# A change to a kernel

A Trainium2 kernel in Tile for eight cores. Each change is traced through the code before it is run; then its result is given, and at the end why.

## The inputs

From the reference program:

~~~python
kernel_name = 'mk_adaln_attn_ffn_d1_seqx_r8_3b5f33'
~~~

The reference program's inputs, by name, type and shape, before any split over the cores:

~~~text
x: bfloat16 [32, 128, 128]
cond_512: bfloat16 [32, 64]
L0_cond_weight: bfloat16 [128, 128]
L0_cond_bias: bfloat16 [128]
L0_cond_affine_w: bfloat16 [128, 64]
L0_cond_affine_b: bfloat16 [128]
L0_attn_Wq: bfloat16 [128, 1024]
L0_attn_Wk: bfloat16 [128, 256]
L0_attn_Wv: bfloat16 [128, 256]
L0_attn_Wpost: bfloat16 [1024, 128]
L0_cond2_k_aff_w: bfloat16 [128, 64]
L0_cond2_k_aff_b: bfloat16 [128]
L0_cond2_k_w: bfloat16 [128, 128]
L0_cond2_k_b: bfloat16 [128]
L0_cond2_o_aff_w: bfloat16 [128, 64]
L0_cond2_o_aff_b: bfloat16 [128]
L0_cond2_o_w: bfloat16 [128, 128]
L0_cond2_o_b: bfloat16 [128]
L0_ffn_gate_w: bfloat16 [8, 128]
L0_ffn_W1: bfloat16 [8, 128, 128]
L0_ffn_b1: bfloat16 [8, 128]
L0_ffn_W2: bfloat16 [8, 128, 128]
L0_ffn_b2: bfloat16 [8, 128]
~~~

## The kernel

This version passes the check below.

~~~python
import math
from concourse import mybir, bass
from concourse.masks import make_identity
from concourse.replica_groups import get_cc_xor_peer_info
dt = mybir.dt
ALU = mybir.AluOpType
AF = mybir.ActivationFunctionType
BF = dt.bfloat16
F32 = dt.float32
FR = dt.float32r
C1 = 25.0
C2 = 64.0
LO, HI = 1e-30, 1e30
def input_shard_spec():
    s = ("core_a", "core_b", "hbm")
    return {"x": (s, None, None), "cond_512": (s, None)}
def kernel(tc, ins, outs):
    nc = tc.nc
    out = outs[0]
    qs = [slice(128 * q, 128 * q + 128) for q in range(4)]
    hv = [slice(0, 256), slice(256, 512)]
    with tc.sbuf_pool(name="sb", bufs=1) as sb, tc.sbuf_pool(name="wk", bufs=3) as wk, \
         tc.psum_pool(name="p1", bufs=4) as p1, tc.psum_pool(name="p2", bufs=4) as p2:
        ET = mybir.EngineType
        def bank(d=F32, n=512):
            return p1.tile([128, n], d, name="b1", tag="b1")
        def bank2(d=F32, n=512):
            return p2.tile([128, n], d, name="b2", tag="b2")
        def spin(n):
            dmy = bank2()
            for _ in range(n):
                nc.tensor.matmul(dmy[:], lhsT=warm[:, 0:128], rhs=warm[:], start=True, stop=True)
        condb = sb.tile([128, 4, 64], BF, name="condb")
        aw = sb.tile([128, 3, 64], BF, name="aw")
        wnat = sb.tile([128, 3, 128], BF, name="wnat")
        xnat = sb.tile([128, 4, 128], BF, name="xnat")
        vcb = sb.tile([128, 2], BF, name="vcb")
        vec = sb.tile([20, 128], BF, name="vec")
        b2n = sb.tile([8, 128], BF, name="b2n")
        wqn = sb.tile([128, 1024], BF, name="wqn")
        wkn = sb.tile([128, 256], BF, name="wkn")
        wvn = sb.tile([128, 256], BF, name="wvn")
        wq = sb.tile([128, 2, 4, 2, 64], FR, name="wq")
        wkk = sb.tile([128, 256], FR, name="wkk")
        wv = sb.tile([128, 256], FR, name="wv")
        wp = sb.tile([128, 8, 128], BF, name="wp")
        w1 = sb.tile([128, 8, 128], BF, name="w1")
        w1r = sb.tile([128, 8, 128], FR, name="w1r")
        w2 = sb.tile([128, 8, 128], BF, name="w2")
        ident = sb.tile([128, 3, 128], BF, name="ident")
        def loads():
            xv = ins["x"][:, :, :].rearrange("b t c -> t b c")
            nc.sync.dma_start(out=aw[:, 0, :], in_=ins["L0_cond_affine_w"][:, :])
            nc.scalar.dma_start(out=condb[:], in_=ins["cond_512"][:, :].partition_broadcast(128))
            nc.sync.dma_start(out=vcb[:, 0:1], in_=ins["L0_cond_affine_b"][:].unsqueeze(1))
            nc.scalar.dma_start(out=wnat[:, 0, :], in_=ins["L0_cond_weight"][:, :])
            nc.sync.dma_start(out=xnat[:, 0:2, :], in_=xv[:, 0:2, :])
            nc.scalar.dma_start(out=xnat[:, 2:4, :], in_=xv[:, 2:4, :])
            nc.sync.dma_start(out=vcb[:, 1:2], in_=ins["L0_cond_bias"][:].unsqueeze(1))
            make_identity(nc, ident[:, 0, :])
            nc.gpsimd.dma_start(out=wkn[:], in_=ins["L0_attn_Wk"][:, :])
            nc.sync.dma_start(out=wqn[:], in_=ins["L0_attn_Wq"][:, :])
            nc.gpsimd.dma_start(out=wvn[:], in_=ins["L0_attn_Wv"][:, :])
            nc.sync.dma_start(out=aw[:, 1, :], in_=ins["L0_cond2_k_aff_w"][:, :])
            nc.sync.dma_start(out=aw[:, 2, :], in_=ins["L0_cond2_o_aff_w"][:, :])
            nc.sync.dma_start(out=wnat[:, 1, :], in_=ins["L0_cond2_k_w"][:, :])
            nc.sync.dma_start(out=wnat[:, 2, :], in_=ins["L0_cond2_o_w"][:, :])
            for i, n in enumerate(["L0_cond2_k_aff_b", "L0_cond2_o_aff_b", "L0_cond2_k_b", "L0_cond2_o_b"]):
                nc.sync.dma_start(out=vec[i:i + 1, :], in_=ins[n][:].unsqueeze(0))
            nc.sync.dma_start(out=vec[4:12, :], in_=ins["L0_ffn_b1"][:, :])
            nc.sync.dma_start(out=vec[12:20, :], in_=ins["L0_ffn_gate_w"][:, :])
            nc.sync.dma_start(out=wp[:], in_=ins["L0_attn_Wpost"][:, :].rearrange("(n k) o -> k n o", k=128))
            nc.sync.dma_start(out=w1[:], in_=ins["L0_ffn_W1"][:, :, :].rearrange("e h f -> h e f"))
            nc.sync.dma_start(out=w2[:], in_=ins["L0_ffn_W2"][:, :, :].rearrange("e h f -> h e f"))
            nc.sync.dma_start(out=b2n[:], in_=ins["L0_ffn_b2"][:, :])
        onesf = sb.tile([128, 2], FR, name="onesf")
        cst = sb.tile([128, 4], F32, name="cst")
        warm = sb.tile([128, 512], BF, name="warm")
        mh = sb.tile([128, 12], F32, name="mh")
        idx = ident[:].rearrange("p a b -> p (a b)")
        identr = sb.tile([128, 2, 128], FR, name="identr")
        idr = identr[:].rearrange("p a b -> p (a b)")
        blk = sb.tile([128, 128], FR, name="blk")
        blkh = sb.tile([128, 16], F32, name="blkh")
        ex32 = sb.tile([128, 32], F32, name="ex32")
        expd = sb.tile([128, 4, 128], FR, name="expd")
        selz = sb.tile([128, 9, 32], BF, name="selz")
        zsum = sb.tile([128, 128], FR, name="zsum")
        oh = sb.tile([128, 8, 128], BF, name="oh")
        prd = [sb.tile([128, 4, 64], F32, name="prd%d" % i) for i in range(3)]
        sr = [sb.tile([128, 4], F32, name="sr%d" % i) for i in range(3)]
        def tr(dst, src, n=128):
            nc.tensor.transpose(dst, src, ident[0:n, 0, 0:n])
        st = sb.tile([128, 3, 4], F32, name="st")
        st2 = sb.tile([128, 3, 4], FR, name="st2")
        vt = sb.tile([128, 20], F32, name="vt")
        vc = sb.tile([128, 2], F32, name="vc")
        def style_a(i):
            nc.vector.tensor_tensor(prd[i][:], condb[:], aw[:, i, :].unsqueeze(1).to_broadcast([128, 4, 64]),
                                    op=ALU.mult)
            nc.vector.reduce_sum(out=sr[i][:], in_=prd[i][:], axis=mybir.AxisListType.X)
        def style_b(i, bias, eng):
            eng.tensor_scalar(st[:, i, :], sr[i][:], 0.125 if i == 0 else 1.0, bias, op0=ALU.mult, op1=ALU.add)
            eng.tensor_tensor(st2[:, i, :], st[:, i, :], st[:, i, :], op=ALU.mult)
        dm = sb.tile([128, 3, 4], F32, name="dm")
        xT = sb.tile([128, 4, 128], F32, name="xT")
        xs = [sb.tile([128, 2, 128], FR, name="xs%d" % i) for i in range(2)]
        y = sb.tile([128, 512], FR, name="y")
        xy = sb.tile([128, 512], FR, name="xy")
        kt = [sb.tile([128, 512], BF, name="kt%d" % i) for i in range(2)]
        qt = [[sb.tile([128, 512], BF, name="qt%d%d" % (p, w)) for w in range(4)] for p in range(2)]
        qtp = [sb.tile([128, 4, 512], BF, name="qtp%d" % p) for p in range(2)]
        va = sb.tile([128, 4, 4, 64], BF, name="va")
        oneb = sb.tile([128, 2], BF, name="oneb")
        wT0 = sb.tile([128, 128], FR, name="wT0")
        w2T = sb.tile([128, 3, 128], FR, name="w2T")
        wTf = sb.tile([128, 2, 128], F32, name="wTf")
        wb = sb.tile([128, 2, 4, 128], FR, name="wb")
        gT = sb.tile([128, 8], FR, name="gT")
        wqnv = wqn[:].rearrange("c (p g w e) -> c p g w e", p=2, g=2, w=4)
        ve = sb.tile([128, 12], F32, name="ve")
        yf = [sb.tile([128, 256], F32, name="yf%d" % i) for i in range(2)]
        if True:
            with tc.manual_schedule(engines={ET.PE, ET.DVE, ET.Activation, ET.Pool}):
                nc.vector.memset(warm[:], 0.5)
                nc.vector.memset(mh[:], -0.5)
                nc.vector.memset(onesf[:].bitcast(F32), 1.0)
                nc.vector.memset(cst[:, 1:2], -C1)
                nc.vector.memset(cst[:, 2:3], -C2)
                loads()
                nc.gpsimd.memset(oneb[:], 1.0)
                nc.gpsimd.tensor_copy(ident[:, 1, :], ident[:, 0, :])
                nc.gpsimd.tensor_copy(ident[:, 2, :], ident[:, 0, :])
                nc.gpsimd.tensor_copy(identr[:], ident[:, 0:2, :])
                nc.gpsimd.memset(expd[:].bitcast(F32), 0.0)
                nc.gpsimd.memset(selz[:], 0.0)
                nc.gpsimd.memset(zsum[:].bitcast(F32), 0.0)
                spin(6)
                nc.vector.reduce_sum(out=blkh[:], in_=ident[:, 0, :].rearrange("p (h d) -> p h d", d=8),
                                     axis=mybir.AxisListType.X)
                nc.vector.reduce_sum(out=ex32[:], in_=ident[:, 0, :].rearrange("p (q h) -> p h q", h=32),
                                     axis=mybir.AxisListType.X)
                style_a(0)
                nc.vector.tensor_copy(vc[:, 0:1], vcb[:, 0:1])
                style_b(0, vc[:, 0:1], nc.vector)
                pw = bank(BF, 1024)
                tr(pw[:, 0:128], wnat[:, 0, :])
                nc.scalar.activation(w2T[:, 0, :], pw[:, 0:128], AF.Square)
                pd = bank()
                spin(1)
                nc.tensor.matmul(pd[:, 0:4], lhsT=w2T[:, 0, :], rhs=st2[:, 0, :], start=True, stop=True)
                px = [bank(BF, 1024), bank(BF, 1024)]
                for b in range(4):
                    tr(px[b // 2][:, 128 * (b % 2):128 * (b % 2) + 128], xnat[:, b, :])
                nc.scalar.copy(wT0[:], pw[:, 0:128])
                pxv = [px[i][:, 0:256].rearrange("p (b t) -> p b t", b=2) for i in range(2)]
                nc.vector.tensor_scalar(ve[:, 0:4], pd[:, 0:4], 1e-8, None, op0=ALU.add)
                nc.vector.tensor_tensor(xs[0][:], pxv[0], st[:, 0, 0:2].unsqueeze(2).to_broadcast([128, 2, 128]),
                                        op=ALU.mult)
                nc.vector.tensor_copy(vc[:, 1:2], vcb[:, 1:2])
                nc.gpsimd.tensor_tensor(dm[:, 0, :], ve[:, 0:4], mh[:, 0:4], op=ALU.pow)
                for b in range(2):
                    nc.scalar.activation(xs[1][:, b, :], pxv[1][:, b, :], AF.Copy, scale=st[:, 0, 2 + b:3 + b])
                py = [bank(), bank()]
                for i in range(2):
                    nc.tensor.matmul(py[i][:, 0:256], lhsT=wT0[:], rhs=xs[i][:].rearrange("p b t -> p (b t)"),
                                     start=True, stop=True)
                spin(6)
                pw2 = bank2(BF, 1024)
                for i in range(2):
                    tr(pw2[:, qs[i]], wnat[:, i + 1, :])
                nc.gpsimd.tensor_copy(wkk[:], wkn[:])
                for g2 in range(2):
                    nc.gpsimd.tensor_copy(wq[:, 0, :, g2, :], wqnv[:, 0, g2, :, :])
                nc.gpsimd.tensor_copy(wv[:], wvn[:])
                for g2 in range(2):
                    nc.gpsimd.tensor_copy(wq[:, 1, :, g2, :], wqnv[:, 1, g2, :, :])
                for i in range(2):
                    for b in range(2):
                        bb = 2 * i + b
                        if i == 0:
                            nc.scalar.activation(yf[i][:, qs[b]], py[i][:, qs[b]], AF.Identity, bias=vc[:, 1:2],
                                                 scale=dm[:, 0, bb:bb + 1])
                        else:
                            nc.vector.tensor_scalar(yf[i][:, qs[b]], py[i][:, qs[b]], dm[:, 0, bb:bb + 1],
                                                    vc[:, 1:2], op0=ALU.mult, op1=ALU.add)
                nc.scalar.copy(xT[:, 0:2, :].rearrange("p b t -> p (b t)"), px[0][:, 0:256])
                nc.scalar.copy(xT[:, 2:4, :].rearrange("p b t -> p (b t)"), px[1][:, 0:256])
                nc.scalar.copy(wTf[:].rearrange("p a b -> p (a b)"), pw2[:, 0:256])
                nc.scalar.activation(w2T[:, 1:3, :].rearrange("p a b -> p (a b)"), pw2[:, 0:256], AF.Square)
                for i in (1, 0):
                    nc.vector.tensor_scalar(y[:, hv[i]], yf[i][:], -256.0, 256.0, op0=ALU.max, op1=ALU.min)
                style_a(1)
                nc.gpsimd.tensor_tensor(xy[:], xT[:].rearrange("p b t -> p (b t)"), y[:], op=ALU.add)
                def qk(lh, dst, act, two):
                    pk = (bank, bank2)[two]()
                    nc.tensor.matmul(pk[:], lhsT=lh, rhs=y[:], start=True, stop=True)
                    if act:
                        nc.scalar.copy(dst, pk[:])
                    else:
                        nc.vector.tensor_copy(dst, pk[:])
                def qchunk(p, w, act, two):
                    qk(wq[:, p, w].rearrange("c g e -> c (g e)"), qtp[p][:, w, :], act, two)
                qk(wkk[:, 0:128], kt[0][:], True, False)
                for w in range(4):
                    qchunk(0, w, w % 2 == 1, w % 2 == 0)
                for i in range(2):
                    pv = (bank, bank2)[i]()
                    for b in range(2):
                        nc.tensor.matmul(pv[:, 256 * b:256 * b + 256], lhsT=y[:, qs[2 * i + b]], rhs=wv[:],
                                         start=True, stop=True)
                    (nc.vector.tensor_copy if i else nc.scalar.copy)(
                        va[:, 2 * i:2 * i + 2], pv[:].rearrange("t (b g e) -> t b g e", b=2, g=4))
                nc.gpsimd.tensor_copy(blk[:].rearrange("p (h d) -> p h d", d=8),
                                      blkh[:].unsqueeze(2).to_broadcast([128, 16, 8]))
                for q in range(4):
                    qr = slice(32 * q, 32 * q + 32)
                    nc.gpsimd.tensor_copy(expd[qr, q, :].rearrange("p (h d) -> p h d", d=8),
                                          ex32[qr, 0:16].unsqueeze(2).to_broadcast([32, 16, 8]))
                nc.gpsimd.tensor_copy(selz[:, :, 0:16], idx[:, 0:128:8].unsqueeze(1).to_broadcast([128, 9, 16]))
                for r in range(1, 8):
                    nc.gpsimd.tensor_copy(selz[:, r, 16:32], idx[:, 128 - 8 * r:256 - 8 * r:8])
                for q in range(4):
                    qr = slice(32 * q, 32 * q + 32)
                    nc.gpsimd.tensor_tensor(zsum[qr, qr].rearrange("p (g h) -> p g h", g=2),
                                            ex32[qr, 0:16].unsqueeze(1).to_broadcast([32, 2, 16]),
                                            ex32[qr, 16:32].unsqueeze(1).to_broadcast([32, 2, 16]), op=ALU.add)
                nc.gpsimd.tensor_copy(oh[:], ident[:, 0, 0:8].unsqueeze(2).to_broadcast([128, 8, 128]))
        x1 = sb.tile([128, 512], FR, name="x1")
        rzall = sb.tile([128, 8, 8], F32, name="rzall")
        rza = [rzall[:, u, :] for u in range(8)]
        good = sb.tile([128, 640], BF, name="good")
        gall = sb.tile([128, 1], BF, name="gall")
        flag = sb.tile([1, 1], dt.int32, name="flag")
        ml = [sb.tile([128, 512], FR, name="ml%d" % i) for i in range(2)]
        def modlin_half(src, i, k):
            for b in range(2):
                bb = 2 * k + b
                ps = bank()[:, 0:128]
                nc.tensor.matmul(ps, lhsT=wb[:, i, bb, :], rhs=src[:, qs[b]], start=True, stop=True)
                s, c = dm[:, i + 1, bb:bb + 1], vt[:, 2 + i:3 + i]
                if b == 0:
                    nc.scalar.activation(ml[i][:, qs[bb]], ps, AF.Identity, bias=c, scale=s)
                else:
                    nc.vector.tensor_scalar(ml[i][:, qs[bb]], ps, s, c, op0=ALU.mult, op1=ALU.add)
        def modlin(srcs, i):
            for k in range(2):
                modlin_half(srcs[k], i, k)
            return ml[i]
        if True:
            def pb_(u):
                return u // 2 % 2, u // 4 * 2 + u % 2
            def S_(u):
                p, b = pb_(u)
                E = wk.tile([128, 2, 4, 128], BF, name="E")
                for g2 in range(2):
                    ps = bank()
                    rs = slice(64 * g2, 64 * g2 + 64)
                    nc.tensor.matmul(ps[:], lhsT=kt[p][rs, qs[b]], rhs=qtp[p][rs, :, qs[b]], start=True, stop=True)
                    nc.scalar.activation(E[:, g2].rearrange("t w s -> t (w s)"), ps[:], AF.Exp,
                                         bias=cst[:, 1:2], scale=0.125)
                return E
            def V_(u, E, po, pt):
                p, b = pb_(u)
                for _ in range((2, 2, 0, 0, 0, 0, 0, 0)[u]):
                    nc.tensor.matmul(po[:], lhsT=warm[:, 0:128], rhs=warm[:], start=True, stop=True)
                zs = pt[:, 256:264]
                for g2 in range(2):
                    for w in range(4):
                        c = 4 * g2 + w
                        nc.tensor.matmul(po[:, 64 * c:64 * c + 64], lhsT=E[:, g2, w, :],
                                         rhs=va[:, b, 2 * p + g2, :], start=True, stop=True)
                        nc.tensor.matmul(zs[:, c:c + 1], lhsT=E[:, g2, w, :], rhs=oneb[:, 0:1], start=True, stop=True)
            def R_(u, po, pt):
                rz = rza[u]
                nc.vector.reciprocal(rz[:], pt[:, 256:264])
                A = wk.tile([128, 512], BF, name="A")
                nc.vector.tensor_tensor(A[:].rearrange("s (c e) -> s c e", c=8),
                                        po[:].rearrange("s (c e) -> s c e", c=8),
                                        rz[:].unsqueeze(2).to_broadcast([128, 8, 64]), op=ALU.mult)
                return A
            def T_(u, A, pt):
                for w in range(4):
                    tr(pt[:, 64 * w:64 * w + 64].bitcast(BF), A[:, qs[w]])
            def C_(u, pt):
                AT = wk.tile([128, 4, 128], BF, name="AT")
                nc.vector.tensor_copy(AT[:].rearrange("c w s -> c (w s)"), pt[:, 0:256].bitcast(BF))
                return AT
            def X_(i):
                nc.tensor.matmul(pp[:, hv[i]], lhsT=idr[:, 0:128], rhs=xy[:, hv[i]], start=True, stop=False)
            def P_(u, AT):
                p, b = pb_(u)
                for w in range(4):
                    nc.tensor.matmul(pp[:, qs[b]], lhsT=wp[:, 4 * p + w, :], rhs=AT[:, w, :],
                                     start=False, stop=(u in (3, 7) and w == 3))
            def styles2():
                pvt = bank2(BF, 1024)
                tr(pvt[:, 0:20], vec[:], 20)
                nc.vector.tensor_copy(vt[:], pvt[:, 0:20])
                nc.vector.tensor_copy(gT[:], pvt[:, 12:20])
                style_a(2)
                for i in (1, 2):
                    style_b(i, vt[:, i - 1:i], nc.gpsimd)
            def demod2():
                pd2 = bank2()
                for i in (1, 2):
                    nc.tensor.matmul(pd2[:, 4 * i:4 * i + 4], lhsT=w2T[:, i, :], rhs=st2[:, i, :], start=True, stop=True)
                nc.vector.tensor_scalar(ve[:, 4:12], pd2[:, 4:12], 1e-8, None, op0=ALU.add)
                nc.gpsimd.tensor_tensor(dm[:, 1:3, :].rearrange("p a b -> p (a b)"), ve[:, 4:12], mh[:, 4:12], op=ALU.pow)
                for i in range(2):
                    nc.gpsimd.tensor_tensor(wb[:, i], wTf[:, i, :].unsqueeze(1).to_broadcast([128, 4, 128]),
                                            st[:, i + 1, :].unsqueeze(2).to_broadcast([128, 4, 128]), op=ALU.mult)
                for i in range(2):
                    nc.gpsimd.tensor_copy(w1r[:, 4 * i:4 * i + 4, :], w1[:, 4 * i:4 * i + 4, :])
            with tc.manual_schedule(engines={ET.PE, ET.DVE, ET.Activation}):
                E_, po_, pt_, A_, AT_ = {}, {}, {}, {}, {}
                pp = bank()
                E_[0] = S_(0)
                qk(wkk[:, 128:256], kt[1][:], False, True)
                qchunk(1, 0, False, True)
                E_[1] = S_(1)
                qchunk(1, 1, False, True)
                for u in range(8):
                    if 1 < u < 7:
                        E_[u + 1] = S_(u + 1)
                    po_[u], pt_[u] = bank2(), bank2()
                    if u > 1:
                        T_(u - 2, A_[u - 2], pt_[u])
                    V_(u, E_[u], po_[u], pt_[u])
                    A_[u] = R_(u, po_[u], pt_[u])
                    if u > 1:
                        AT_[u - 2] = C_(u - 2, pt_[u])
                    if u > 2:
                        if u == 7:
                            X_(1)
                        P_(u - 3, AT_[u - 3])
                        if u == 6:
                            nc.scalar.copy(x1[:, hv[0]], pp[:, hv[0]])
                    if u == 0:
                        qchunk(1, 2, True, True)
                        qchunk(1, 3, True, True)
                    if u == 1:
                        E_[2] = S_(2)
                        X_(0)
                        styles2()
                    if u == 3:
                        demod2()
                for u in (6, 7):
                    pt_[u + 2] = bank2()
                    T_(u, A_[u], pt_[u + 2])
                    AT_[u] = C_(u, pt_[u + 2])
                P_(5, AT_[5])
                modlin_half(x1[:, hv[0]], 0, 0)
                P_(6, AT_[6])
                P_(7, AT_[7])
                nc.scalar.copy(x1[:, hv[1]], pp[:, hv[1]])
                spin(1)
                modlin_half(x1[:, hv[1]], 0, 1)
        if True:
            def safe_attention():
                AX = mybir.AxisListType.X
                with tc.For_i(0, 512, 128) as b0:
                    bs_ = bass.ds(b0, 128)
                    pb = bank()[:, 0:128]
                    vb = wk.tile([128, 4, 64], BF, name="vb", bufs=1)
                    nc.vector.tensor_copy(vb[:], va[:].rearrange("t b g e -> t (b g e)")[:, bass.ds(b0 * 2, 256)]
                                          .rearrange("t (g e) -> t g e", g=4))
                    for p in range(2):
                        qb = wk.tile([128, 4, 128], BF, name="qb", bufs=1)
                        kb = wk.tile([128, 128], BF, name="kb", bufs=1)
                        nc.gpsimd.tensor_copy(qb[:], qtp[p][:, :, bs_])
                        nc.gpsimd.tensor_copy(kb[:], kt[p][:, bs_])
                        A = wk.tile([128, 512], BF, name="A")
                        for g2 in range(2):
                            rs = slice(64 * g2, 64 * g2 + 64)
                            ps = bank()
                            for w in range(4):
                                nc.tensor.matmul(ps[:, qs[w]], lhsT=qb[rs, w, :], rhs=kb[rs, :],
                                                 start=True, stop=True)
                            nm = wk.tile([128, 4], F32, name="nm")
                            nc.vector.tensor_reduce(out=nm[:], in_=ps[:].rearrange("s (w t) -> s w t", w=4), axis=AX,
                                                    op=ALU.max)
                            nc.vector.tensor_scalar(nm[:], nm[:], -0.125, None, op0=ALU.mult)
                            Es = wk.tile([128, 4, 128], F32, name="Es", bufs=1)
                            for w in range(4):
                                nc.scalar.activation(Es[:, w, :], ps[:, qs[w]], AF.Exp, bias=nm[:, w:w + 1],
                                                     scale=0.125)
                            zr = wk.tile([128, 4], F32, name="zr")
                            nc.vector.reduce_sum(out=zr[:], in_=Es[:], axis=AX)
                            nc.vector.reciprocal(zr[:], zr[:])
                            En = wk.tile([128, 4, 128], BF, name="En", bufs=1)
                            nc.vector.tensor_tensor(En[:], Es[:], zr[:].unsqueeze(2).to_broadcast([128, 4, 128]),
                                                    op=ALU.mult)
                            pe = bank2(BF, 1024)
                            for w in range(4):
                                tr(pe[:, qs[w]], En[:, w, :])
                            ET_ = wk.tile([128, 4, 128], BF, name="ET", bufs=1)
                            nc.vector.tensor_copy(ET_[:].rearrange("t w s -> t (w s)"), pe[:, 0:512])
                            po = bank2()
                            for w in range(4):
                                nc.tensor.matmul(po[:, 64 * w:64 * w + 64], lhsT=ET_[:, w, :],
                                                 rhs=vb[:, 2 * p + g2, :], start=True, stop=True)
                            nc.vector.tensor_copy(A[:, hv[g2]], po[:, 0:256])
                        pt = bank2()
                        T_(0, A, pt)
                        AT = C_(0, pt)
                        for w in range(4):
                            nc.tensor.matmul(pb, lhsT=wp[:, 4 * p + w, :], rhs=AT[:, w, :],
                                             start=(p == 0 and w == 0), stop=(p == 1 and w == 3))
                    nc.vector.tensor_tensor(x1[:, bs_], pb, xy[:, bs_], op=ALU.add)
                modlin([x1[:, hv[0]], x1[:, hv[1]]], 0)
                mx, za, rk, d = [sb.tile([128, 512], F32, name="sf%d" % k) for k in range(4)]
                nc.vector.memset(mx[:], -3.0e38)
                nc.vector.memset(us[:], 0.0)
                nc.vector.memset(za[:], 0.0)
                def score(r0):
                    pr = bank2()
                    idb = wk.tile([128, 128], FR, name="idb")
                    nc.gpsimd.tensor_copy(idb[:], idr[:, bass.ds(r0, 128)])
                    nc.tensor.matmul(pr[:], lhsT=idb[:], rhs=kx[:], start=True, stop=True)
                    nc.scalar.copy(rk[:], pr[:])
                    pd_ = wk.tile([128, 512], FR, name="pr")
                    nc.vector.tensor_tensor(pd_[:], rk[:], kx[:], op=ALU.mult)
                    sc = bank()
                    nc.tensor.matmul(sc[:], lhsT=blk[:], rhs=pd_[:], start=True, stop=True)
                    return sc
                with tc.For_i(0, 128, 8) as r0:
                    sc = score(r0)
                    nc.vector.tensor_tensor(mx[:], sc[:], mx[:], op=ALU.max)
                with tc.For_i(0, 128, 8) as r0:
                    sc = score(r0)
                    nc.vector.tensor_tensor(d[:], sc[:], mx[:], op=ALU.subtract)
                    nc.scalar.activation(d[:], d[:], AF.Exp, scale=isq8)
                    nc.vector.tensor_tensor(za[:], za[:], d[:], op=ALU.add)
                    nc.vector.tensor_tensor(d[:], d[:], rk[:], op=ALU.mult)
                    nc.vector.tensor_tensor(us[:], us[:], d[:], op=ALU.add)
                nc.vector.reciprocal(za[:], za[:])
                nc.vector.tensor_tensor(us[:], us[:], za[:], op=ALU.mult)
                nc.vector.memset(zh[:].bitcast(F32), 0.5)
            kx = ml[0]
            KR = [sb.tile([128, 512], BF, name="KR%d" % r) for r in range(9)]
            nc.gpsimd.tensor_copy(KR[0][:], kx[:])
            pu = bank()
            pz = bank()[:, 0:128]
            isq8 = 1.0 / math.sqrt(8.0)
            def zacc(r, first, last):
                for q in range(4):
                    nc.tensor.matmul(pz[32 * q:32 * q + 32, :], lhsT=selz[:, r, :], rhs=Er_[r][:, qs[q]],
                                     start=first, stop=last, tile_position=(0, 32 * q))
            rot_, sp_, pr_, Er_, Ta_, Tb_ = {}, {}, {}, {}, {}, {}
            def rot(r):
                rot_[r] = bank2()
                nc.tensor.matmul(rot_[r][:], lhsT=idr[:, 8 * r:8 * r + 128], rhs=kx[:], start=True, stop=True)
            def prod(r):
                pr_[r] = wk.tile([128, 512], FR, name="pr")
                if r == 0:
                    nc.scalar.activation(pr_[r][:], kx[:], AF.Square)
                else:
                    nc.vector.tensor_tensor(pr_[r][:], rot_[r][:], kx[:], op=ALU.mult)
            def krot(r):
                nc.scalar.copy(KR[r][:], rot_[r][:])
            def scores(r):
                sp_[r] = bank()
                nc.tensor.matmul(sp_[r][:], lhsT=blk[:], rhs=pr_[r][:], start=True, stop=True)
            def expo(r):
                Er_[r] = wk.tile([128, 512], BF, name="Er", bufs=6)
                nc.scalar.activation(Er_[r][:], sp_[r][:], AF.Exp, bias=cst[:, 2:3], scale=isq8)
            def prodv(r):
                if r == 0:
                    Ta_[0] = wk.tile([128, 512], FR, name="T0")
                    nc.gpsimd.tensor_tensor(Ta_[0][:], Er_[0][:], kx[:], op=ALU.mult)
                    return
                Ta_[r] = wk.tile([128, 512], BF, name="Ta")
                nc.vector.tensor_tensor(Ta_[r][:], KR[r][:], Er_[r][:], op=ALU.mult)
                if r < 8:
                    Tb_[r] = wk.tile([128, 512], BF, name="Tb", bufs=4)
                    (nc.gpsimd if r in PB else nc.vector).tensor_tensor(Tb_[r][:], KR[0][:], Er_[r][:], op=ALU.mult)
            def outa(r, first=False, last=False):
                nc.tensor.matmul(pu[:], lhsT=(idr if r == 0 else idx)[:, 0:128], rhs=Ta_[r][:], start=first, stop=last)
            def outb(r):
                nc.tensor.matmul(pu[:], lhsT=idx[:, 128 - 8 * r:256 - 8 * r], rhs=Tb_[r][:], start=False, stop=False)
            PB = (2, 4, 6)
            ZG = {2: (1, 0), 4: (2, 3), 6: (4, 5), 8: (6, 7, 8)}
            with tc.manual_schedule(engines={ET.PE, ET.DVE, ET.Activation}):
                rot(1)
                prod(0)
                prod(1)
                rot(2)
                krot(1)
                scores(0)
                prod(2)
                rot(3)
                expo(0)
                prodv(0)
                prod(3)
                scores(1)
                rot(4)
                rzf = rzall[:].rearrange("p u c -> p (u c)")
                nc.gpsimd.tensor_scalar(good[:, 0:64], rzf, LO, None, op0=ALU.is_gt)
                nc.gpsimd.tensor_scalar(good[:, 64:128], rzf, HI, None, op0=ALU.is_lt)
                nc.gpsimd.tensor_scalar(good[:, 128:640], Er_[0][:], HI, None, op0=ALU.is_le)
                expo(1)
                scores(2)
                krot(2)
                for r in range(1, 9):
                    prodv(r)
                    if r + 3 < 9:
                        prod(r + 3)
                    if r < 8:
                        expo(r + 1)
                        if r + 2 < 9:
                            krot(r + 2)
                            scores(r + 2)
                        if r + 4 < 9:
                            rot(r + 4)
                    for k in ZG.get(r, ()):
                        zacc(k, k == 1, k == 8)
                    if r - 1 in PB:
                        outb(r - 1)
                    outa(r, first=(r == 1), last=(r == 8))
                    if r < 8 and r not in PB:
                        outb(r)
                    if r == 4:
                        outa(0)
                    if r == 5:
                        pg = bank2()
                        for k in range(5):
                            nc.tensor.matmul(pg[:, 0:1], lhsT=good[:, 128 * k:128 * k + 128], rhs=oneb[:, 0:1],
                                             start=(k == 0), stop=(k == 4))
                        nc.vector.tensor_scalar(gall[:], pg[:, 0:1], 639.5, None, op0=ALU.is_gt)
                    if r == 6:
                        pg = bank2()
                        nc.tensor.matmul(pg[0:1, 0:1], lhsT=gall[:], rhs=oneb[:, 0:1], start=True, stop=True)
                        nc.vector.tensor_scalar(flag[:], pg[0:1, 0:1], 127.5, None, op0=ALU.is_lt)
            fv = nc.values_load(flag[0:1, 0:1], min_val=0, max_val=1,
                                skip_runtime_bounds_check_because="the flag is the result of a comparison, 0 or 1")
            us = sb.tile([128, 512], F32, name="us")
            zh = sb.tile([128, 128], FR, name="zh")
            with tc.manual_schedule(engines={ET.PE, ET.DVE, ET.Activation}):
                nc.scalar.copy(us[:], pu[:])
                nc.vector.tensor_copy(zh[:], pz)
            with tc.If(fv > 0, preferred_fallthrough_block=False):
                safe_attention()
            z2 = sb.tile([128, 128], FR, name="z2")
            pzs = bank()
            with tc.manual_schedule(engines={ET.PE, ET.DVE, ET.Activation}):
                nc.tensor.matmul(pzs[:, 0:128], lhsT=zsum[:], rhs=zh[:], start=True, stop=True)
                spin(3)
                with nc.allow_low_precision("fp32r"):
                    nc.vector.reciprocal(z2[:], pzs[:, 0:128])
            a2 = [sb.tile([128, 256], FR, name="a2%d" % i) for i in range(2)]
            for i in range(2):
                pzb = bank2()
                for q in range(2):
                    nc.tensor.matmul(pzb[:, qs[q]], lhsT=expd[:, 2 * i + q, :], rhs=z2[:], start=True, stop=True)
                nc.vector.tensor_tensor(a2[i][:], pzb[:, 0:256], us[:, hv[i]], op=ALU.mult)
            spin(2)
            x2 = modlin([a2[0][:], a2[1][:]], 1)
            spin(2)
            if True:
                h = [sb.tile([128, 2, 512], BF, name="h%d" % k) for k in range(4)]
                hs = [[sb.tile([128, 2, 256], BF, name="hs%d%d" % (i, k)) for k in range(4)] for i in range(2)]
                m8 = sb.tile([128, 4, 8], F32, name="m8")
                lg = sb.tile([128, 4, 8], F32, name="lg")
                rep = sb.tile([128, 4, 8], F32, name="rep")
                el = sb.tile([128, 4, 8], F32, name="el")
                sums = sb.tile([128, 4], F32, name="sums")
                rs_ = sb.tile([128, 4], F32, name="rs_")
                tv = sb.tile([128, 4, 8], F32, name="tv")
                mask = sb.tile([128, 4, 8], FR, name="mask")
                cnt = sb.tile([8, 1], F32, name="cnt")
                call = sb.tile([8, 8, 1], F32, name="call")
                tot = sb.tile([8, 1], F32, name="tot")
                kc = sb.tile([8, 1], F32, name="kc")
                comb = sb.tile([128, 4, 8], BF, name="comb")
                cT = sb.tile([128, 512], BF, name="cT")
                nc.gpsimd.memset(cT[:], 0.0)
                nc.gpsimd.memset(tv[:], 3.0e38)
                bc_ = {}
                def comb_(i, k):
                    bc = bc_[i, k] = bank() if (i, k) in ((0, 0), (0, 1), (1, 1), (1, 2)) else bank2()
                    for d in range(2):
                        nc.tensor.matmul(bc[:, hv[d]], lhsT=oh[:, 2 * k + d, :], rhs=cT[:, hv[i]],
                                         start=True, stop=True)
                    bcv = bc[:].rearrange("f (d t) -> f d t", d=2)
                    if k == 1:
                        bs = wk.tile([128, 2, 256], BF, name="bs")
                        nc.scalar.copy(bs[:], bcv)
                        nc.gpsimd.tensor_tensor(hs[i][k][:], bs[:], h[k][:, :, hv[i]], op=ALU.mult)
                    else:
                        nc.vector.tensor_tensor(hs[i][k][:], bcv, h[k][:, :, hv[i]], op=ALU.mult)
                def zrelu(e, between=None):
                    zz = bank2()
                    nc.tensor.matmul(zz[:], lhsT=w1r[:, e, :], rhs=x2[:], start=True, stop=True)
                    if between:
                        between()
                    nc.scalar.activation(h[e // 2][:, e % 2], zz[:], AF.Relu, bias=vt[:, 4 + e:5 + e])
                with tc.manual_schedule(engines={ET.PE, ET.DVE, ET.Activation}):
                    pf = [bank()[:, 0:256].rearrange("p (j c) -> p j c", j=2) for i in range(2)]
                    x1v = x1[:].rearrange("c (i p j) -> c i j p", i=2, j=2)
                    pl = bank()[:, 0:32].rearrange("p (b e) -> p b e", b=4)
                    for b in range(4):
                        nc.tensor.matmul(pl[:, b, :], lhsT=x2[:, qs[b]], rhs=gT[:], start=True, stop=True)
                    nc.vector.tensor_copy(lg[:], pl)
                    for b in range(4):
                        nc.vector.max(out=m8[:, b, :], in_=lg[:, b, :])
                    nc.vector.tensor_copy(tv[:, :, 0:2], m8[:, :, 0:2])
                    for b in range(4):
                        nc.vector.match_replace(out=rep[:, b, :], in_to_replace=tv[:, b, :], in_values=lg[:, b, :],
                                                imm_value=-3.0e38)
                    nc.vector.tensor_scalar(mask[:], rep[:], -3.0e38, None, op0=ALU.is_equal)
                    nc.vector.tensor_tensor(el[:], lg[:], m8[:, :, 0:1].to_broadcast([128, 4, 8]), op=ALU.subtract)
                    zrelu(0)
                    zrelu(1)
                    nc.scalar.activation(el[:], el[:], AF.Exp)
                    zrelu(2)
                    zrelu(3)
                    for i in range(2):
                        for j in range(2):
                            nc.tensor.matmul(pf[i][:, j, :], lhsT=x1v[:, i, j], rhs=idr[:, 0:128],
                                             start=(j == 0), stop=False)
                    pc = bank()
                    for b in range(4):
                        nc.tensor.matmul(pc[0:8, 0:2], lhsT=mask[:, b, :], rhs=onesf[:],
                                         start=(b == 0), stop=(b == 3))
                    nc.vector.tensor_copy(cnt[:], pc[0:8, 0:1])
                    nc.vector.reduce_sum(out=sums[:], in_=el[:], axis=mybir.AxisListType.X)
                    nc.vector.reciprocal(rs_[:], sums[:])
                    nc.vector.tensor_tensor(el[:], el[:], mask[:], op=ALU.mult)
                    nc.vector.tensor_tensor(comb[:], el[:], rs_[:].unsqueeze(2).to_broadcast([128, 4, 8]), op=ALU.mult)
                    with tc.collective(replica_groups=[list(range(8))], shared_outs=[call[:]], sems=1) as cc:
                        (rsem,) = cc.sems
                        inc = cc.remote_dma_broadcast_einops(call[:], cnt[:], remote_sem=rsem, repeat="R p f -> S p R f")
                        cc.wait_inc(rsem, inc, acquire=[call[:]])
                    zrelu(4)
                    zrelu(5)
                    pct = bank(BF, 1024)[0:8, 0:512]
                    for b in range(4):
                        tr(pct[:, qs[b]], comb[:, b, :])
                    nc.vector.reduce_sum(out=tot[:], in_=call[:].rearrange("p r f -> p (r f)"), axis=mybir.AxisListType.X)
                    nc.vector.tensor_scalar(kc[:], tot[:], 640.5, None, op0=ALU.is_le)
                    nc.vector.tensor_scalar(cT[0:8, :], pct, kc[:], None, op0=ALU.mult)
                    zrelu(6)
                    zrelu(7, lambda: (comb_(0, 0), comb_(0, 1)))
                cTv = cT[0:8, :].rearrange("e (i p j) -> e i j p", i=2, j=2)
                of = [sb.tile([128, 2, 128], BF, name="of%d" % i) for i in range(2)]
                def fin(i, k):
                    for e in (2 * k, 2 * k + 1):
                        hv_ = hs[i][k][:, e % 2].rearrange("f (p j) -> f j p", j=2)
                        for j in range(2):
                            nc.tensor.matmul(pf[i][:, j, :], lhsT=hv_[:, j], rhs=w2[:, e, :],
                                             start=False, stop=(e == 7 and j == 1))
                def bias2(i):
                    for j in range(2):
                        nc.tensor.matmul(pf[i][:, j, :], lhsT=cTv[:, i, j], rhs=b2n[:], start=False, stop=False)
                def evac_of(i):
                    nc.scalar.copy(of[i][:].rearrange("p j c -> p (j c)"), pf[i].rearrange("p j c -> p (j c)"))
                def ffn_half(i):
                    if i == 0:
                        comb_(0, 2)
                        bias2(0)
                        comb_(1, 0)
                        fin(0, 0)
                        comb_(0, 3)
                        comb_(1, 1)
                        fin(0, 2)
                        comb_(1, 2)
                        fin(0, 1)
                        comb_(1, 3)
                        fin(0, 3)
                    else:
                        bias2(1)
                        for k in (0, 1, 2, 3):
                            fin(1, k)
                    evac_of(i)
            every = [sb.tile([128, 8, 256], BF, name="every%d" % i) for i in range(2)]
            ov = out[:, :, :].rearrange("b t c -> (b t c)").rearrange("(r i p f) -> i p r f", r=8, i=2, p=128)
            mm_engines = {ET.PE, ET.DVE, ET.Activation}
            with tc.manual_schedule(engines=mm_engines):
                ffn_half(0)
                ffn_half(1)
            with tc.collective(replica_groups=[list(range(8))], shared_outs=[e_[:] for e_ in every], sems=4) as cc:
                ofv = [of[i][:].rearrange("p j c -> p (j c)") for i in range(2)]
                for arm in tc.SwitchCoreId([ET.Pool, ET.SP, ET.Activation]):
                    rank = arm.logical % 8
                    peers = {r: get_cc_xor_peer_info(arm.logical - rank + r, r, node_id_4=arm.node_id_4)
                             for r in range(1, 8)}
                    if rank:
                        pi = peers[rank]
                        for i in range(2):
                            cc.remote_dma(every[i][:, rank, :], ofv[i], remote_sem=cc.sems[2 * i + rank // 4],
                                          pid=pi.peer_pid, routing_id=pi.peer_routing_id,
                                          dma_engine_mask=pi.peer_dma_mask)
                    else:
                        cc.wait_entry_barrier(synchronizes=[e_[:] for e_ in every])
                        for i in range(2):
                            eng = (nc.sync, nc.scalar)[i]
                            eng.dma_start(out=ov[i, :, 0, :], in_=ofv[i])
                            for k, rr in enumerate((range(1, 4), range(4, 8))):
                                cc.wait_inc(cc.sems[2 * i + k],
                                            sum(bin(peers[r].peer_dma_mask).count("1") for r in rr),
                                            acquire=[every[i][:, rr[0]:rr[-1] + 1, :]])
                                (eng if k else nc.sync).dma_start(out=ov[i, :, rr[0]:rr[-1] + 1, :],
                                                                  in_=every[i][:, rr[0]:rr[-1] + 1, :])
~~~

## The check

Each version is built for the chip and then run in the instruction-level simulator with its race detector on. The run must end, and the outputs must be finite and agree with the reference within bounds. A version can fail by a data race, a semaphore race, a deadlock, NaN or inf, wrong values, a read of memory that it has not written, or a refusal by the build. The simulator fills memory that was never written with NaN and refuses most reads of bytes that still belong to an earlier tile. Tile gives a tile its slot at its first write; tiles of one tag take their slots in the order in which the code first writes them, while other ready work may be reordered; a deadlock over slots is found when the kernel is built.

## Change 1, to the kernel above

~~~diff
--- before.py
+++ after.py
@@ -436,7 +436,7 @@
                     nc.vector.tensor_tensor(us[:], us[:], d[:], op=ALU.add)
                 nc.vector.reciprocal(za[:], za[:])
                 nc.vector.tensor_tensor(us[:], us[:], za[:], op=ALU.mult)
-                nc.vector.memset(zh[:].bitcast(F32), 0.5)
+                nc.vector.memset(z2[:].bitcast(F32), 1.0)
             kx = ml[0]
             KR = [sb.tile([128, 512], BF, name="KR%d" % r) for r in range(9)]
             nc.gpsimd.tensor_copy(KR[0][:], kx[:])
@@ -536,18 +536,17 @@
                                 skip_runtime_bounds_check_because="the flag is the result of a comparison, 0 or 1")
             us = sb.tile([128, 512], F32, name="us")
             zh = sb.tile([128, 128], FR, name="zh")
+            z2 = sb.tile([128, 128], FR, name="z2")
+            pzs = bank()
             with tc.manual_schedule(engines={ET.PE, ET.DVE, ET.Activation}):
                 nc.scalar.copy(us[:], pu[:])
                 nc.vector.tensor_copy(zh[:], pz)
+                nc.tensor.matmul(pzs[:, 0:128], lhsT=zsum[:], rhs=zh[:], start=True, stop=True)
+                with nc.allow_low_precision("fp32r"):
+                    nc.vector.reciprocal(z2[:], pzs[:, 0:128])
             with tc.If(fv > 0, preferred_fallthrough_block=False):
                 safe_attention()
-            z2 = sb.tile([128, 128], FR, name="z2")
-            pzs = bank()
-            with tc.manual_schedule(engines={ET.PE, ET.DVE, ET.Activation}):
-                nc.tensor.matmul(pzs[:, 0:128], lhsT=zsum[:], rhs=zh[:], start=True, stop=True)
-                spin(3)
-                with nc.allow_low_precision("fp32r"):
-                    nc.vector.reciprocal(z2[:], pzs[:, 0:128])
+            spin(4)
             a2 = [sb.tile([128, 256], FR, name="a2%d" % i) for i in range(2)]
             for i in range(2):
                 pzb = bank2()
~~~

### Trace

1. Hunks in order. (a) In `safe_attention`, the memset of `zh` to 0.5 becomes a memset of `z2` to 1.0. (b) Before the `tc.If`, `z2` (SBUF, [128,128], float32r) and `pzs` (tag `b1`, pool `p1`) are created. The `zsum` matmul and the reciprocal join the block that copies `pu` to `us` and `pz` to `zh`. (c) After the `tc.If`, the old creation, matmul, `spin(3)` and reciprocal go, and a bare `spin(4)` (tag `b2`) comes in.

2. Name binding for hunk (a). Does `z2` exist when `safe_attention` is traced? The function is a closure called at `safe_attention()` inside the If, and `z2 = sb.tile(...)` now stands above it. The name resolves to the same tile that `rhs=z2[:]` reads later. `us` is also bound before the call, as before.

3. Arithmetic of the safe path. `ex32[p,h]` is 1 where p % 32 == h. `zsum[qr,qr]` in column (g,h) is `ex32[:,h] + ex32[:,16+h]`, so each column has exactly two ones. With `zh` at 0.5 the old sum was 0.5 + 0.5 = 1 and its reciprocal 1. Writing 1.0 straight into `z2` gives the same `pzb`: `expd[32q+h, q, 8h+d]` is a single one per output row, so `pzb` is 1 and `a2` equals `us`. The safe path has already normalised `us` by `za`, so its value is kept.

4. Arithmetic of the ordinary path. `zh` comes from `pz`, `zsum` adds the two 16-row groups and the reciprocal goes to `z2`. All 128 rows of `pz` are written by the four `zacc` quadrants at partitions 0, 32, 64, 96, and `zacc(1, True, ...)` starts each. The last is `zacc(8, False, True)` in trip r = 8. The same operands meet, only earlier than the branch.

5. Could the early reciprocal produce inf where none arose before? `prod(0)` is a square, so the r = 0 score is not negative, and `expo` adds bias -64. The term is at least about 1.6e-28, which float32 and bfloat16 hold. Its reciprocal is at most about 6e27. Should `Er_` overflow, `pz` and the `us` copy would already carry bad values before the branch in the old order. Afterwards the memset covers all of `z2` and `us` is reset with `nc.vector.memset(us[:], 0.0)`. The accumulated value is written over completely.

6. PSUM slots of `b1`. `p1` has 4. `pu` and `pz` are held to the end of the r loop, and the scores rotate through the other two. By hand: `sp_[0]`, `sp_[1]` take them first, `sp_[2]` waits for `expo(0)`, which is coded before `scores(2)`. A middle trip, r = 3, runs `expo(4)` and then `scores(5)`, needing the slot of `sp_[3]`, read by `expo(3)` in trip 2. The last scores are `sp_[7]` and `sp_[8]`, read by `expo(7)` in trip 6 and `expo(8)` in trip 7. The next first write, `pzs`, needs one slot, and `sp_[7]`'s readers all come earlier. The copies of `pu` and `pz` precede it in code too. No cycle forms.

7. Does `pzs` stay held through the If and starve the loops there? Its last access is `nc.vector.reciprocal(z2[:], pzs[:, 0:128])`, above the branch. Inside, `pb` and the rotating `ps` find four free slots, then `pd`-like tiles are in `b2`. Nothing after the If names `pzs`.

8. Bank conflicts. PE writes `pzs` while ACT may still be reading `pu` for `us`. These are two live tiles in separate banks, padded to one bank each. The DVE reads of `pz` and then `pzs` follow in its own queue, with the matmul depending on `zh`. The same-engine hazard for `z2` (reciprocal, then memset in the branch) is a tracked write after write on one tile.

9. Operand rules. The matmul is unchanged: float32r on both sides, 128 columns, under the 512 limit. The memset of a bitcast view in SBUF is of the form used on `onesf`, with float32 constant 1.0, exact in any rounding. The reciprocal keeps its `allow_low_precision` scope.

10. `spin(4)` outside a manual block. It allocates one `b2` tile, writes it four times with `start=True` from `warm` (set at the top) and is never read. Its slot comes before the first `pzb`. `b2` holders before the `tc.If`, `rot_[8]` and the two `pg`, all have finished readers: `krot(8)`, `gall`, `flag`; the branch reads its own `b2` tiles inside it. The release follows the last matmul, so `pzb` cannot hang. The removed `spin(3)` had no reader or wait either.

11. Weighing. No fault was found. The riskiest new access is the branch's write to `z2`, between a reciprocal before the If and matmul reads after it. The line `nc.vector.memset(z2[:].bitcast(F32), 1.0)` covers the whole tile and Tile tracks both edges as it did for `us`. The forecast is a pass.

Verdict before the run: it passes the check (chance of passing: 93 in 100).

### Result

The version passed the check.

## Why change 1 passed

A near version deadlocked:

~~~text
concourse.bass_interp.DeadlockException: Deadlock detected!
Tile b1_923 (needed by I-902, BassTileConditionalBlock from kernel.py::543) is waiting for a slot of tag 'b1' (without tag= or offset=, a tile's tag is its name) of pool 'p1' (bufs=4); only 1 of that tag's slots is held (by b1_709), but this control-flow block can't start until as many are free as its body uses.
If the tiles on a line above must be live at the same time, raise bufs= for their tag or give some of them another tag.
Core 0, ins I-1148, InstMatmult from kernel.py::548 deadlocked waiting for instruction I-1144, InstMemset from kernel.py::439 to complete in instruction I-1148
[cut]
~~~

From that version to this one:

~~~diff
--- before.py
+++ after.py
@@ -437,11 +437,10 @@
                 nc.vector.reciprocal(za[:], za[:])
                 nc.vector.tensor_tensor(us[:], us[:], za[:], op=ALU.mult)
-                nc.vector.memset(zh[:].bitcast(F32), 0.5)
+                nc.vector.memset(z2[:].bitcast(F32), 1.0)
             kx = ml[0]
             KR = [sb.tile([128, 512], BF, name="KR%d" % r) for r in range(9)]
             nc.gpsimd.tensor_copy(KR[0][:], kx[:])
             pu = bank()
-            pz4 = bank()
-            pz = pz4[:, 0:128]
+            pz = bank()[:, 0:128]
             isq8 = 1.0 / math.sqrt(8.0)
             def zacc(r, first, last):
@@ -538,16 +537,15 @@
             us = sb.tile([128, 512], F32, name="us")
             zh = sb.tile([128, 128], FR, name="zh")
+            z2 = sb.tile([128, 128], FR, name="z2")
+            pzs = bank()
             with tc.manual_schedule(engines={ET.PE, ET.DVE, ET.Activation}):
                 nc.scalar.copy(us[:], pu[:])
                 nc.vector.tensor_copy(zh[:], pz)
+                nc.tensor.matmul(pzs[:, 0:128], lhsT=zsum[:], rhs=zh[:], start=True, stop=True)
+                with nc.allow_low_precision("fp32r"):
+                    nc.vector.reciprocal(z2[:], pzs[:, 0:128])
             with tc.If(fv > 0, preferred_fallthrough_block=False):
                 safe_attention()
-            z2 = sb.tile([128, 128], FR, name="z2")
-            pzs = pz4[:, 128:256]
-            with tc.manual_schedule(engines={ET.PE, ET.DVE, ET.Activation}):
-                nc.tensor.matmul(pzs, lhsT=zsum[:], rhs=zh[:], start=True, stop=True)
-                spin(3)
-                with nc.allow_low_precision("fp32r"):
-                    nc.vector.reciprocal(z2[:], pzs)
+            spin(4)
             a2 = [sb.tile([128, 256], FR, name="a2%d" % i) for i in range(2)]
             for i in range(2):
~~~

The place that could most easily break is the set of `b1` slots at `tc.If`. The rule comes from the message: a control-flow block "can't start until as many are free as its body uses", and `b1` has `bufs=4`. The body takes `b1` tiles for `pb`, `ps`, `sc` and in `modlin_half`. It could not start with one slot held, so it needs all four.

In the near version `pzs = pz4[:, 128:256]` shared the tile of `pz`, and its matmul stood after the If. One slot therefore stayed held, by `b1_709`. It is `pz4`, the only `b1` tile in that code with accesses on both sides of the If. Counted from the hunk header, line 543 is the `tc.If`, line 548 is that matmul (I-1148) and line 439 is the memset of `zh` (I-1144). The matmul reads `zh`, so it waited for the memset in the branch. The block waited for the slot, and the slot's remaining users, this matmul and the reciprocal behind it, waited for the block. The message calls this a deadlock.

Here `pz` is its own tile, last read by `nc.vector.tensor_copy(zh[:], pz)`. The new `pzs = bank()` is last read by `nc.vector.reciprocal(z2[:], pzs[:, 0:128])`, above the If. `pu` ends at `nc.scalar.copy(us[:], pu[:])`. No `b1` tile lives across the block.

The value survives because `z2` is set to 1.0 in the branch, where two `zh` entries of 0.5 formerly summed to 1. The kernel before the change was protected too: its `pz` ended before the If and its `pzs` was first written after it.

On a chip. No chip run of this version is shown, and a pass in the simulator leaves that open.

The trace in hindsight. Step 7 decided it: it asks whether `pzs` is held through the If and closes that with the reciprocal above the branch. It lacks the rule that the block needs all its slots free at the start; the last reads of `pu` and `pz`, needed as well, stand in step 6.

Step 6 is false in "the scores rotate through the other two" for the early scores and in "`sp_[2]` waits for `expo(0)`". A slot is given at first write: `pu` is first written by `outa(1)` in trip 1, after `scores(3)`, and `pz` in trip 2. So `sp_[0]` to `sp_[3]` can take four slots. Its end, with `pzs` finding a free slot, stands. Step 7 is loose in "`pd`-like tiles are in `b2`": the body's `b2` tiles are `pe`, `po`, `pt` and `pr`, while `pd_` is in SBUF. It also leaves out the `b1` tiles of `score` and `modlin_half`. The result settles the slot doubts of steps 6, 7 and 10 for the build.

To carry over. When PSUM work moves across a `tc.If`, check that no tile of a tag the body uses, but which the body itself does not access, has accesses on both sides of the block, a slice of a shared tile included, if the body needs every slot of that tag.
